# Expert phase: the six output row-tiles spread over four PSUM banks with adjusted tensor/vector waits, and the semaphore declarations regrouped and renamed

A Trainium2 kernel in raw Bass, reviewed for correctness before it was run.

## The reference

~~~python
import numpy as np
import jax
import jax.numpy as jnp
def _softmax(x, axis=-1):
    return jax.nn.softmax(x, axis=axis)
def _gelu(x):
    return jax.nn.gelu(x, approximate=True)
def _silu(x):
    return jax.nn.silu(x)
def _sigmoid(x):
    return jax.nn.sigmoid(x)
def _layernorm(x, axis=-1, eps=1e-05):
    m = jnp.mean(x, axis=axis, keepdims=True)
    v = jnp.var(x, axis=axis, keepdims=True)
    return (x - m) / jnp.sqrt(v + eps)
def _scatter_add(tgt, idx, src, axis=0):
    return tgt.at[idx].add(src)
def _segment_sum(src, seg, n):
    return jax.ops.segment_sum(src, seg, n)
kernel_name = 'mk_early_fusion_d1_tok_img1024_r4_8daf4b'
def setup_inputs(seed: int=0):
    np.random.seed(seed)
    _w = jnp.asarray
    def _rec_inputs():
        import jax
        import jax.numpy as jnp
        _rk = jax.random.key(seed)
        x = -0.00016672 + 0.999947 * jax.random.normal(jax.random.fold_in(_rk, 1), (32, 3, 96, 96), jnp.float32)
        txt = 0.00140885 + 1.4139 * jax.random.normal(jax.random.fold_in(_rk, 2), (32, 32, 256), jnp.float32)
        return (x, txt)
    x, txt = _rec_inputs()
    def _L0_tok_setup():
        import jax, jax.numpy as jnp
        import numpy as np
        B, C, H, W = (64, 3, 96, 96)
        P = 16
        NP = H // P * (W // P)
        PD = C * P * P
        ED = 256
        NCLS = 1
        def _layernorm(x, g, b, eps=1e-05):
            mu = jnp.mean(x, axis=-1, keepdims=True)
            var = jnp.mean(jnp.square(x - mu), axis=-1, keepdims=True)
            return (x - mu) * jax.lax.rsqrt(var + eps) * g + b
        key = jax.random.key(seed)
        ks = jax.random.split(key, 8)
        x = jax.random.normal(ks[0], (B, C, H, W), dtype=jnp.float32)
        ln1_g = jnp.ones((PD,), jnp.float32)
        ln1_b = jnp.zeros((PD,), jnp.float32)
        W_proj = jax.random.normal(ks[1], (PD, ED), jnp.float32) / np.sqrt(PD)
        b_proj = jnp.zeros((ED,), jnp.float32)
        ln2_g = jnp.ones((ED,), jnp.float32)
        ln2_b = jnp.zeros((ED,), jnp.float32)
        cls_token = jax.random.normal(ks[2], (1, NCLS, ED), jnp.float32)
        pos_emb = jax.random.normal(ks[3], (1, NP + NCLS, ED), jnp.float32)
        return {'x': x, 'ln1_g': ln1_g, 'ln1_b': ln1_b, 'W_proj': W_proj, 'b_proj': b_proj, 'ln2_g': ln2_g, 'ln2_b': ln2_b, 'cls_token': cls_token, 'pos_emb': pos_emb}
    _L0_tok_all = _L0_tok_setup()
    _L0_tok_in = {k: v for k, v in _L0_tok_all.items() if k in ('ln1_g', 'ln1_b', 'W_proj', 'b_proj', 'ln2_g', 'ln2_b', 'cls_token', 'pos_emb')}
    del _L0_tok_all
    def _L0_attn_setup():
        import jax, jax.numpy as jnp
        import numpy as np
        B, S, D = (2, 512, 256)
        H, P = (16, 64)
        NUM_OUT = 256
        key = jax.random.key(seed)
        ks = jax.random.split(key, 9)
        sc = 0.05
        return {'x': jax.random.normal(ks[0], (B, S, D), jnp.float32), 'q_w': jax.random.normal(ks[1], (H, P, D), jnp.float32) * sc, 'q_b': jax.random.normal(ks[2], (H, 1, P), jnp.float32) * sc, 'k_w': jax.random.normal(ks[3], (H, P, D), jnp.float32) * sc, 'k_b': jax.random.normal(ks[4], (H, 1, P), jnp.float32) * sc, 'v_w': jax.random.normal(ks[5], (H, P, D), jnp.float32) * sc, 'v_b': jax.random.normal(ks[6], (H, 1, P), jnp.float32) * sc, 'l_w': jax.random.normal(ks[7], (NUM_OUT, P * H), jnp.float32) * sc, 'l_b': jax.random.normal(ks[8], (1, NUM_OUT), jnp.float32) * sc}
    _L0_attn_all = _L0_attn_setup()
    _L0_attn_in = {k: v for k, v in _L0_attn_all.items() if k in ('q_w', 'q_b', 'k_w', 'k_b', 'v_w', 'v_b', 'l_w', 'l_b')}
    del _L0_attn_all
    def _L0_ffn_setup():
        import jax, jax.numpy as jnp
        import numpy as np
        import math
        N_EXP = 8
        TOP_K = 2
        CAPACITY_FACTOR = 1.25
        def _capacity(num_tokens):
            cap = math.floor(TOP_K * CAPACITY_FACTOR * num_tokens / N_EXP)
            cap += cap % 2
            return int(cap)
        key = jax.random.key(seed)
        k1, k2, k3, k4 = jax.random.split(key, 4)
        B, C, d = (4, 256, 256)
        x = jax.random.normal(k1, (B, C, d), dtype=jnp.float32)
        w_g = jax.random.normal(k2, (d, N_EXP), dtype=jnp.float32) * 0.02
        c_fc = jax.random.normal(k3, (N_EXP, d, 4 * d), dtype=jnp.float32) * 0.02
        c_proj = jax.random.normal(k4, (N_EXP, 4 * d, d), dtype=jnp.float32) * 0.02
        return {'x': x, 'w_g': w_g, 'c_fc': c_fc, 'c_proj': c_proj}
    _L0_ffn_all = _L0_ffn_setup()
    _L0_ffn_in = {k: v for k, v in _L0_ffn_all.items() if k in ('w_g', 'c_fc', 'c_proj')}
    del _L0_ffn_all
    return {'x': x, 'txt': txt, 'L0_tok_ln1_g': _L0_tok_in['ln1_g'], 'L0_tok_ln1_b': _L0_tok_in['ln1_b'], 'L0_tok_W_proj': _L0_tok_in['W_proj'], 'L0_tok_b_proj': _L0_tok_in['b_proj'], 'L0_tok_ln2_g': _L0_tok_in['ln2_g'], 'L0_tok_ln2_b': _L0_tok_in['ln2_b'], 'L0_tok_cls_token': _L0_tok_in['cls_token'], 'L0_tok_pos_emb': _L0_tok_in['pos_emb'], 'L0_attn_q_w': _L0_attn_in['q_w'], 'L0_attn_q_b': _L0_attn_in['q_b'], 'L0_attn_k_w': _L0_attn_in['k_w'], 'L0_attn_k_b': _L0_attn_in['k_b'], 'L0_attn_v_w': _L0_attn_in['v_w'], 'L0_attn_v_b': _L0_attn_in['v_b'], 'L0_attn_l_w': _L0_attn_in['l_w'], 'L0_attn_l_b': _L0_attn_in['l_b'], 'L0_ffn_w_g': _L0_ffn_in['w_g'], 'L0_ffn_c_fc': _L0_ffn_in['c_fc'], 'L0_ffn_c_proj': _L0_ffn_in['c_proj']}
def reference(x, txt, L0_tok_ln1_g, L0_tok_ln1_b, L0_tok_W_proj, L0_tok_b_proj, L0_tok_ln2_g, L0_tok_ln2_b, L0_tok_cls_token, L0_tok_pos_emb, L0_attn_q_w, L0_attn_q_b, L0_attn_k_w, L0_attn_k_b, L0_attn_v_w, L0_attn_v_b, L0_attn_l_w, L0_attn_l_b, L0_ffn_w_g, L0_ffn_c_fc, L0_ffn_c_proj):
    import jax
    import jax.numpy as jnp
    def _L0_tok_ref(x, ln1_g, ln1_b, W_proj, b_proj, ln2_g, ln2_b, cls_token, pos_emb):
        import jax, jax.numpy as jnp
        import numpy as np
        B, C, H, W = (64, 3, 96, 96)
        P = 16
        NP = H // P * (W // P)
        PD = C * P * P
        ED = 256
        NCLS = 1
        def _layernorm(x, g, b, eps=1e-05):
            mu = jnp.mean(x, axis=-1, keepdims=True)
            var = jnp.mean(jnp.square(x - mu), axis=-1, keepdims=True)
            return (x - mu) * jax.lax.rsqrt(var + eps) * g + b
        b = x.shape[0]
        h, w = (H // P, W // P)
        patches = x.reshape(b, C, h, P, w, P)
        patches = patches.transpose(0, 2, 4, 3, 5, 1).reshape(b, h * w, P * P * C)
        z = _layernorm(patches, ln1_g, ln1_b)
        z = jnp.einsum('bnp,pe->bne', z, W_proj) + b_proj
        z = _layernorm(z, ln2_g, ln2_b)
        cls = jnp.broadcast_to(cls_token, (b, NCLS, ED))
        z = jnp.concatenate([cls, z], axis=1)
        z = z + pos_emb
        return z
    def _L0_attn_ref(x, q_w, q_b, k_w, k_b, v_w, v_b, l_w, l_b):
        import jax, jax.numpy as jnp
        import numpy as np
        B, S, D = (2, 512, 256)
        H, P = (16, 64)
        NUM_OUT = 256
        q = jnp.einsum('bsd,hpd->bhsp', x, q_w) + q_b
        k = jnp.einsum('bsd,hpd->bhsp', x, k_w) + k_b
        v = jnp.einsum('bsd,hpd->bhsp', x, v_w) + v_b
        scores = jnp.einsum('bhqp,bhkp->bhqk', q, k) / jnp.sqrt(jnp.float32(P))
        attn = jax.nn.softmax(scores, axis=2)
        ctx = jnp.einsum('bhqk,bhkp->bqhp', attn, v)
        concat = ctx.reshape(ctx.shape[0], ctx.shape[1], H * P)
        out = concat @ l_w.T + l_b
        return out
    def _L0_ffn_ref(x, w_g, c_fc, c_proj):
        import jax, jax.numpy as jnp
        import numpy as np
        import math
        N_EXP = 8
        TOP_K = 2
        CAPACITY_FACTOR = 1.25
        def _capacity(num_tokens):
            cap = math.floor(TOP_K * CAPACITY_FACTOR * num_tokens / N_EXP)
            cap += cap % 2
            return int(cap)
        B, C, d = x.shape
        T = B * C
        cap = _capacity(T)
        xt = x.reshape(T, d)
        logits = xt @ w_g
        top_v, top_i = jax.lax.top_k(logits, TOP_K)
        full = jnp.full_like(logits, -jnp.inf)
        full = full.at[jnp.arange(T)[:, None], top_i].set(top_v)
        probs = jax.nn.softmax(full, axis=-1)
        exp_mask = jax.nn.one_hot(top_i, N_EXP, dtype=jnp.int32)
        exp_mask = jnp.transpose(exp_mask, (1, 0, 2))
        exp_rank = jnp.cumsum(exp_mask.reshape(TOP_K * T, N_EXP), axis=0) - 1
        exp_rank = exp_rank.reshape(TOP_K, T, N_EXP)
        exp_mask = exp_mask * (exp_rank < cap).astype(jnp.int32)
        exp_rank = jnp.sum(exp_mask * exp_rank, axis=-1)
        exp_weights = exp_mask.astype(x.dtype) * probs[None]
        rank_oh = jax.nn.one_hot(exp_rank, cap, dtype=x.dtype)
        cb_weight = jnp.einsum('kte,ktc->tec', exp_weights, rank_oh)
        sec_mask = (cb_weight != 0).astype(x.dtype)
        exp_batches = jnp.einsum('tec,td->ecd', sec_mask, xt)
        h = jax.nn.gelu(jnp.einsum('ecd,edf->ecf', exp_batches, c_fc), approximate=False)
        exp_out = jnp.einsum('ecf,efd->ecd', h, c_proj)
        out = cb_weight.reshape(T, N_EXP * cap) @ exp_out.reshape(N_EXP * cap, d)
        return out.reshape(B, C, d)
    h = _L0_tok_ref(x, L0_tok_ln1_g, L0_tok_ln1_b, L0_tok_W_proj, L0_tok_b_proj, L0_tok_ln2_g, L0_tok_ln2_b, L0_tok_cls_token, L0_tok_pos_emb)
    h = jnp.concatenate([h, txt], axis=1)
    h = h + _L0_attn_ref(_layernorm(h, axis=-1), L0_attn_q_w, L0_attn_q_b, L0_attn_k_w, L0_attn_k_b, L0_attn_v_w, L0_attn_v_b, L0_attn_l_w, L0_attn_l_b)
    h = h + _L0_ffn_ref(_layernorm(h, axis=-1), L0_ffn_w_g, L0_ffn_c_fc, L0_ffn_c_proj)
    return h
_drawn_inputs = setup_inputs
def setup_inputs(seed=0):
    import zlib
    import numpy as np
    out = dict(_drawn_inputs(seed))
    spreads = {'L0_tok_ln1_g': (1.0, 0.2),
     'L0_tok_ln1_b': (0.0, 0.1),
     'L0_tok_b_proj': (0.0, 0.1),
     'L0_tok_ln2_g': (1.0, 0.2),
     'L0_tok_ln2_b': (0.0, 0.1)}
    factors = {'L0_attn_q_b': 8.0, 'L0_attn_k_b': 7.643}
    for name, (base, spread) in spreads.items():
        noise = np.random.default_rng([zlib.crc32(name.encode()), seed]).standard_normal(out[name].shape)
        drawn = base * np.exp(spread * noise) if base else spread * noise
        out[name] = jnp.asarray(drawn.astype(out[name].dtype))
    for name, factor in factors.items():
        out[name] = (out[name] * factor).astype(out[name].dtype)
    return out
~~~

## The kernel before

This version passed the check below.

Parts that the change does not touch are left out, as marked.

~~~python
from contextlib import ExitStack
import concourse.bass as bass
from concourse import mybir
F32 = mybir.dt.float32
F32R = mybir.dt.float32r
BF16 = mybir.dt.bfloat16
I32 = mybir.dt.int32
U32 = mybir.dt.uint32
ALU = mybir.AluOpType
ACT = mybir.ActivationFunctionType
AX = mybir.AxisListType.X
BATCH, SEQ, D = 32, 69, 256
NPATCH, NTXT, PD = 36, 32, 768
HEADS, HD = 16, 64
NEXP, FF, TOPK = 8, 1024, 2
TOKENS = BATCH * SEQ
CAP = TOPK * 5 * TOKENS // (4 * NEXP)
CAP += CAP % 2
EPS = 1e-5
SCALE = HD ** -0.5
KD = D // 128
KP = PD // 128
KF = FF // 128
PAIRS = HEADS // 2
PT = BATCH * NPATCH // 128
PIECES = range(2, 8)
PIECE = 3 * HEADS * HD // len(PIECES)
BPG = 4
GROUPS = BATCH // BPG
GT = BPG * SEQ
TPG = 3
TR = GT // TPG
TILES = GROUPS * TPG
NQKV = 3 * PAIRS
START = [*range(8), *range(16, 20), *range(8, 16), *range(20, NQKV)]
UNITS = 2 * BPG
UH = HEADS // 2
UP = UH // 2
ROW = D + 1 + NEXP
NSLOT = NEXP * CAP
XR = CAP // 6
XT = CAP // XR
HALVES = ((0, CAP // 2 + CAP // 2 % 2), (CAP // 2 + CAP // 2 % 2, CAP))
CHOICES = TOPK * NEXP
PICKS = 11
PLACED = 5
FOUND = 4
FAR = 1 << 20
# ... lines 49 to 58 left out
POS_RUNS = runs(0, 1 + NPATCH)
PATCH_RUNS = runs(1, NPATCH)
TEXT_RUNS = runs(1 + NPATCH, NTXT)
# ... lines 62 to 106 left out
def program(nc, patches, txt, ln1_g, ln1_b, w_proj, b_proj, ln2_g, ln2_b, cls, pos,
            w_qkv, b_qkv, w_l, b_l, w_g, c_fc, c_proj, ident_in, out):
    USE = bank_uses()
    z_dram = nc.dram_tensor("patch_rows", (PT * 128, D), F32, kind="Internal").ap()
    slots_dram = nc.dram_tensor("slot_rows", (TOPK * NSLOT, ROW), F32, kind="Internal").ap()
    ctx = ExitStack()
    with ctx:
        def sb(name, shape, dt=F32, stack=ctx):
            return stack.enter_context(nc.sbuf_tensor(name, shape, dt))
        def sem(name):
            return ctx.enter_context(nc.semaphore(name))
        pair = [ctx.enter_context(nc.psum_tensor(f"pair{i}", [128, 2, 512], F32)) for i in range(2)]
        shared = [ctx.enter_context(nc.psum_tensor(f"shared{i}", [128, 512], F32)) for i in range(2)]
        vt_ps = ctx.enter_context(nc.psum_tensor("vt_ps", [128, 512], F32))
        ct_ps = ctx.enter_context(nc.psum_tensor("ct_ps", [128, 512], F32))
# ... lines 122 to 216 left out
            raw_pj = sb("raw_pj", [128, KF, D], F32, cmem)
            fc_hi = sb("fc_hi", [128, KD, FF], F32R, cmem)
            fc_lo = sb("fc_lo", [128, KD, FF], F32R, cmem)
            pj_hi = sb("pj_hi", [128, KF, D], F32R, cmem)
            pj_lo = sb("pj_lo", [128, KF, D], F32R, cmem)
            xe_hi = sb("xe_hi", [128, KD, CAP], F32R, cmem)
            xe_lo = sb("xe_lo", [128, KD, CAP], F32R, cmem)
            act_f = [sb(f"act_f{i}", [128, CAP], F32, cmem) for i in range(2)]
            act_hi = sb("act_hi", [128, KF, CAP], F32R, cmem)
            act_lo = sb("act_lo", [128, KF, CAP], F32R, cmem)
            xg = [sb("xg0", [XR, XT, ROW], F32, cmem), xg1]
            yrow = [sb(f"yrow{i}", [XR, XT, D], F32, cmem) for i in range(2)]
        s_const, s_wp, s_gain, s_small, s_wll = (sem(n) for n in ("s_const", "s_wp", "s_gain", "s_small", "s_wll"))
        s_wql = [sem(f"s_wql{i}") for i in range(2)]
        s_patch = [sem(f"s_patch{i}") for i in range(2)]
        s_pos, s_ident, s_wq_lo2 = (sem(n) for n in ("s_pos", "s_ident", "s_wq_lo2"))
        s_a_rs, s_a_nb, s_z_rs, s_n_rs, s_m_rs, s_half = (sem(n) for n in ("s_a_rs", "s_a_nb", "s_z_rs", "s_n_rs", "s_m_rs", "s_half"))
        s_class, s_text = sem("s_class"), sem("s_text")
        s_zdma = [sem(f"s_zdma{i}") for i in range(2)]
        s_rows = [sem(f"s_rows{i}") for i in range(2)]
        s_a_ln, s_pn, s_pT, s_pT_hi, s_pT_lo, s_z, s_z1, s_zn, s_zrow, s_wp_hi, s_wp_lo, s_b1w, s_bw, s_zb = (
            sem(n) for n in ("s_a_ln", "s_pn", "s_pT", "s_pT_hi", "s_pT_lo", "s_z", "s_z1", "s_zn", "s_zrow",
                             "s_wp_hi", "s_wp_lo", "s_b1w", "s_bw", "s_zb"))
        s_z_ln, s_zmul = sem("s_z_ln"), sem("s_zmul")
        s_wq_hi, s_wq_lo, s_wl_hi, s_wl_lo = (sem(n) for n in ("s_wq_hi", "s_wq_lo", "s_wl_hi", "s_wl_lo"))
        s_full = [sem(f"s_full{i}") for i in range(2)]
        s_free = [sem(f"s_free{i}") for i in range(2)]
        s_h, s_n_ln, s_xn, s_xT_hi, s_xT_lo, s_qkv = (sem(n) for n in ("s_h", "s_n_ln", "s_xn", "s_xT_hi", "s_xT_lo", "s_qkv"))
        s_vt, s_score, s_top, s_sub, s_exp, s_zs, s_zi, s_val, s_ctx, s_c_hi, s_c_lo = (
            sem(n) for n in ("s_vt", "s_score", "s_top", "s_sub", "s_exp", "s_zs", "s_zi", "s_val", "s_ctx", "s_c_hi", "s_c_lo"))
        s_yT, s_h2, s_m_ln, s_x2, s_x2T, s_logit, s_h2_out = (
            sem(n) for n in ("s_yT", "s_h2", "s_m_ln", "s_x2", "s_x2T", "s_logit", "s_h2_out"))
        s_masks, s_pick, s_place, s_found, s_found_ix, s_chosen, s_rank, s_gap, s_egap, s_prob, s_x2c, s_fill, s_sent = (
            sem(n) for n in ("s_masks", "s_pick", "s_place", "s_found", "s_found_ix", "s_chosen", "s_rank", "s_gap", "s_egap",
                             "s_prob", "s_x2c", "s_fill", "s_sent"))
        s_pool = sem("s_pool")
        s_fcl, s_pjl, s_fc_hi, s_fc_lo, s_pj_hi, s_pj_lo = (
            sem(n) for n in ("s_fcl", "s_pjl", "s_fc_hi", "s_fc_lo", "s_pj_hi", "s_pj_lo"))
        s_xg = [sem(f"s_xg{i}") for i in range(2)]
        s_xe, s_xe_hi, s_xe_lo, s_mid, s_gelu, s_act_hi, s_act_lo, s_y, s_yrow, s_added = (
            sem(n) for n in ("s_xe", "s_xe_hi", "s_xe_lo", "s_mid", "s_gelu", "s_act_hi", "s_act_lo", "s_y", "s_yrow", "s_added"))
        def use(kind, step, shift, c):
            bank = USE[(kind, step.i + shift, c)][0]
            return bank, lambda i: USE[(kind, i + shift, c)][1]
        def f32(ap):
            return ap.bitcast(F32)
        def piece(st, shift=0):
            c = st.of(lambda i: (i + shift - 2) * PIECE)
            return slice(c, c + PIECE) if st.k is None else bass.ds(c, PIECE)
        every = rows[:, :, :].rearrange("p (g t) d -> p t g d", t=TPG)
        block = ctx.enter_context(nc.Block())
        @block.sync
        def _(sp):
            sp.dma_start(patch[0], patches[0]).then_inc(s_patch[0], 16)
            sp.dma_start(g1_sb[:, :], ln1_g).then_inc(s_gain, 16)
            sp.dma_start(b1_sb[:, :], ln1_b).then_inc(s_gain, 16)
            sp.dma_start(wp_raw, w_proj.rearrange("(k p) n -> p k n", p=128)).then_inc(s_wp, 16)
            sp.dma_start(ident[:, :], ident_in).then_inc(s_ident, 16)
            sp.dma_start(patch[1], patches[1]).then_inc(s_patch[1], 16)
            sp.dma_start(g2_sb[:, :], ln2_g.broadcast_to([128, D])).then_inc(s_small, 16)
            sp.dma_start(b2_sb[:, :], ln2_b.broadcast_to([128, D])).then_inc(s_small, 16)
            sp.dma_start(zb_sb[:, :], b_proj.broadcast_to([128, D])).then_inc(s_small, 16)
            sp.dma_start(bq_sb[:, :], b_qkv).then_inc(s_const, 16)
            sp.dma_start(bl_sb[:, :], b_l).then_inc(s_const, 16)
            sp.dma_start(wg_sb[:, :, :], w_g.rearrange("(k p) n -> p k n", p=128)).then_inc(s_const, 16)
            txt_seq = txt.rearrange("(g b) s d -> b s g d", b=BPG)
            def load_rows(st, shift):
# ... lines 284 to 292 left out
            def stage_a(st):
                if st.i + 1 in PIECES:
                    wait_apart(sp, s_wq_hi, st, lambda i: i - 2)
                    w = piece(st, 1)
                    sp.dma_start(wq_raw[:, :, w], w_qkv.rearrange("(k p) n -> p k n", p=128)[:, :, w])\
                      .then_inc(s_wql[(st.i + 1) % 2], 16)
                if st.i + 2 < PT:
                    wait_apart(sp, s_pT, st, lambda i: i + 1)
                    j = st.of(lambda i: i + 2)
                    sp.dma_start(patch[st.i % 2], patches[bass.ds(j, 1), :, :].rearrange("o p n -> (o p) n"))\
                      .then_inc(s_patch[st.i % 2], 16)
                if st.i == 0:
                    sp.dma_start(wl_raw, w_l.rearrange("(k p) n -> p k n", p=128)).then_inc(s_wll, 16)
                if st.i == 1:
                    for b in range(BPG):
                        t, r = divmod(b * SEQ, TR)
                        sp.dma_start(every[r:r + 1, t, :, :], cls.unsqueeze(1).broadcast_to([1, GROUPS, D]))\
                          .then_inc(s_class, 16)
                if st.i == 2:
                    for b, n, r, t, m in TEXT_RUNS:
                        sp.dma_start(every[r:r + m, t, :, :], txt_seq[b, n:n + m, :, :]).then_inc(s_text, 16)
                if PT - 2 <= st.i <= PT:
                    load_rows(Step(st.i), 2 - PT)
                if st.i >= 2:
                    j = st.of(lambda i: i - 2)
                    wait_apart(sp, s_zrow, st, lambda i: i - 1)
                    sp.dma_start(z_dram[bass.ds(j * 128, 128), :], z_row[st.i % 2][:, :]).then_inc(s_zdma[st.i % 2], 16)
            sweep(sp, stage_a, PT + 2, 3, 4, 2)
            out_tile = out.rearrange("(t p) d -> p t d", p=TR)
            def stage_b(st):
                if st.i + 3 < GROUPS:
                    load_rows(st, 3)
                if st.i == 0:
                    sp.wait_ge(s_pool, 3)
                    slots = slots_dram.rearrange("(k e t p) n -> e p k t n", k=TOPK, e=NEXP, p=XR)
                    for e in range(NEXP):
                        for k in range(TOPK):
                            sp.dma_start(slots[e, :, k, :, :], xg[1][:, :, :]).then_inc(s_fill, 16)
                g = st.of(lambda i: i)
                wait_apart(sp, s_h2, st, lambda i: i + 1)
                sp.dma_start(out_tile[:, bass.ds(g * TPG, TPG), :], h2[:, :, :]).then_inc(s_h2_out, 16)
            sweep(sp, stage_b, GROUPS, 1, 3, 2)
            def load_fc(e):
                sp.dma_start(raw_fc[:, :, :], c_fc[e].rearrange("o (k p) n -> p (o k) n", p=128)).then_inc(s_fcl, 16)
            def load_pj(e):
                sp.dma_start(raw_pj[:, :, :], c_proj[e].rearrange("o (k p) n -> p (o k) n", p=128)).then_inc(s_pjl, 16)
# ... lines 339 to 345 left out
                if st.i + 1 < NEXP:
                    nxt = st.of(lambda i: i + 1)
                    wait_apart(sp, s_fc_lo, st, lambda i: 4 * (i + 1))
                    load_fc(bass.ds(nxt, 1))
                    wait_apart(sp, s_pj_lo, st, lambda i: 4 * (i + 1))
                    load_pj(bass.ds(nxt, 1))
            sweep(sp, stage_d, NEXP, 1, 1, 2)
            sp.wait_ge(s_h2_out, 16 * GROUPS)
            sp.wait_ge(s_added, 16 * XT * NEXP)
        @block.gpsimd
        def _(pool):
            pool.memset(half[:, :], -0.5).then_inc(s_half, 1)
            pool.memset(pos_sb[:, :, :], 0.0).then_inc(s_pool, 1)
            pool.memset(xg[1][:, :, :], 0.0).then_inc(s_pool, 1)
            pool.wait_ge(s_pool, 2)
            pool.memset(xg[1][:, :, D:D + 1].bitcast(I32), FAR).then_inc(s_pool, 1)
            pool.memset(ones[:, :], 1.0).then_inc(s_masks, 1)
            pool.memset(tri[:, :], 1.0).then_inc(s_masks, 1)
            pool.memset(minus1[:, :], -1.0).then_inc(s_masks, 1)
            pool.wait_ge(s_masks, 3)
            pool.affine_select(out=tri[:, :], in_=tri[:, :], compare_op=ALU.is_gt, fill=0.0, base=0,
                               pattern=[[1, TR]], channel_multiplier=-1).then_inc(s_masks, 1)
            pool.iota(carry[:, :], pattern=[[NSLOT, TOPK], [CAP, NEXP]], base=0, channel_multiplier=0,
                      allow_small_or_imprecise_dtypes=True).then_inc(s_masks, 1)
            pool.iota(expert[:, :, :], pattern=[[0, TPG], [1, NEXP]], base=0, channel_multiplier=0,
                      allow_small_or_imprecise_dtypes=True).then_inc(s_masks, 1)
            pool.iota(limit[:, :, :, :], pattern=[[0, TPG], [NSLOT, TOPK], [CAP, NEXP]], base=CAP, channel_multiplier=0,
                      allow_small_or_imprecise_dtypes=True).then_inc(s_masks, 1)
            pool.iota(place_of[:, :, :], pattern=[[CAP, NEXP], [XR, XT]], base=0, channel_multiplier=1,
                      allow_small_or_imprecise_dtypes=True).then_inc(s_masks, 1)
            pool.iota(ids[:, :, :], pattern=[[TR, TILES], [0, 1]], base=0, channel_multiplier=1).then_inc(s_masks, 1)
            def root(rs, st, ready, f, done):
                wait(pool, ready, st, f)
                pool.tensor_tensor(rs, rs, half[0:rs.shape[0], 0:rs.shape[1]], ALU.pow).then_inc(done, 1)
            def add_positions(st, shift):
                g = st.of(lambda i: i + shift)
                wait(pool, s_rows[(st.i + shift) % 2], st, lambda i: 16 * len(PATCH_RUNS) * ((i + shift) // 2 + 1))
                r = rows[:, g * TPG:(g + 1) * TPG, 0:D] if st.k is None else rows[:, bass.ds(g * TPG, TPG), 0:D]
                pool.tensor_tensor(r, r, pos_sb[:, :, :], ALU.add).then_inc(s_h, 1)
            def root_patches(st, shift):
                root(a_rs[:, :], st, s_a_ln, lambda i: 3 * (i + shift + 1), s_a_rs)
                pool.tensor_tensor(a_nb[:, :], a_mv[:, 0:1], minus1[:, 0:1], ALU.mult).then_inc(s_a_nb, 1)
                wait(pool, s_a_nb, st, lambda i: 2 * (i + shift) + 1)
                wait(pool, s_a_rs, st, lambda i: i + shift + 1)
                pool.tensor_tensor(a_nb[:, :], a_nb[:, :], a_rs[:, :], ALU.mult).then_inc(s_a_nb, 1)
            def root_in(st, shift):
                root(n_rs[:, :], st, s_n_ln, lambda i: 3 * (i + shift + 1), s_n_rs)
            def stage_a(st):
                if st.i == PT - 1:
                    pool.wait_ge(s_pos, 16 * len(POS_RUNS))
                    pool.wait_ge(s_class, 16 * BPG)
                    pool.wait_ge(s_text, 16 * len(TEXT_RUNS))
                    add_positions(Step(0), 0)
                if st.i == PT:
# ... lines 400 to 402 left out
                if st.i >= 2:
                    p = st.i % 2
                    wait(pool, s_zn, st, lambda i: i - 1)
                    pool.tensor_tensor(z_row[p][:, :], z_row[p][:, :], g2_sb[:, :], ALU.mult).then_inc(s_zmul, 1)
                    wait(pool, s_zmul, st, lambda i: i - 1)
                    pool.tensor_tensor(z_row[p][:, :], z_row[p][:, :], b2_sb[:, :], ALU.add).then_inc(s_zrow, 1)
                if 1 <= st.i <= PT:
                    root(z_rs[:, :], st, s_z_ln, lambda i: 3 * i, s_z_rs)
                if st.i in PIECES:
                    w = piece(st)
                    wait(pool, s_wq_hi, st, lambda i: i - 1)
                    pool.tensor_tensor(wq_lo[:, 0, w], wq_raw[:, 0, w], f32(wq_hi[:, 0, w]), ALU.subtract)\
                        .then_inc(s_wq_lo, 1)
            pool.wait_ge(s_half, 1)
            pool.wait_ge(s_masks, 3)
            root_patches(Step(0), 0)
            for _, n, r, t, m in POS_RUNS:
                pool.dma_start(pos_sb[r:r + m, t, :], pos[n:n + m, :]).then_inc(s_pos, 16)
            pool.wait_ge(s_small, 48)
            sweep(pool, stage_a, PT + 2, 3, 4, 2)
            def root_mid(st, shift):
                if st.i + shift >= 1:
                    wait_apart(pool, s_sent, st, lambda i: 16 * TOPK * TPG * (i + shift))
                root(m_rs[:, :], st, s_m_ln, lambda i: 3 * (i + shift + 1), s_m_rs)
                g = st.of(lambda i: i + shift)
                t = slice(g * TPG, (g + 1) * TPG) if st.k is None else bass.ds(g * TPG, TPG)
                pool.tensor_copy(sent[:, :, D:D + 1].bitcast(I32), ids[:, t, :]).then_inc(s_x2c, 1)
            def weigh(st, shift):
                def before(n):
                    wait(pool, s_prob, st, lambda i: 6 * (i + shift) + n)
                wait(pool, s_pick, st, lambda i: PICKS * (i + shift + 1))
                pool.tensor_tensor(gap[:, :], best[:, 1, :], best[:, 0, :], ALU.subtract).then_inc(s_gap, 1)
                wait(pool, s_egap, st, lambda i: i + shift + 1)
                pool.tensor_tensor(denom[:, :], e_gap[:, :], minus1[0:TR, :], ALU.subtract).then_inc(s_prob, 1)
                before(1)
                pool.tensor_tensor(prob[:, 0, :], denom[:, :], minus1[0:TR, :], ALU.pow).then_inc(s_prob, 1)
                before(2)
                pool.tensor_tensor(prob[:, 1, :], prob[:, 0, :], e_gap[:, :], ALU.mult).then_inc(s_prob, 1)
                before(3)
                for k in range(TOPK):
                    pool.tensor_tensor(part[:, k, :, :], chosen[:, :, k, :],
                                       prob[:, k, :].unsqueeze(2).broadcast_to([TR, TPG, NEXP]), ALU.mult).then_inc(s_prob, 1)
                before(5)
                pool.tensor_tensor(sent[:, :, D + 1:], part[:, 0, :, :], part[:, 1, :, :], ALU.add).then_inc(s_prob, 1)
            def send(st, shift):
                wait(pool, s_prob, st, lambda i: 6 * (i + shift + 1))
                wait(pool, s_place, st, lambda i: PLACED * (i + shift + 1))
                wait(pool, s_x2c, st, lambda i: i + shift + 1)
                wait(pool, s_x2, st, lambda i: i + shift + 1)
                if st.k is not None:
                    pool.nop(nofuse=True)
                for k in range(TOPK):
                    for t in range(TPG):
                        pool.indirect_dma_start(slots_dram,
                                                bass.IndirectOffsetOnAxis(ap=slot_ix[:, t, k:k + 1].bitcast(U32), axis=0),
                                                sent[:, t, :], None, bounds_check=TOPK * NSLOT - 1, oob_is_err=False)\
                            .then_inc(s_sent, 16)
            def stage_b(st):
                if st.i + 1 < GROUPS:
                    root_in(st, 1)
# ... lines 463 to 469 left out
                if st.i == 0:
                    pool.wait_ge(s_masks, 9)
                if st.i == 1:
                    pool.wait_ge(s_fill, 16 * TOPK * NEXP)
            add_positions(Step(0), 1)
            sweep(pool, stage_b, GROUPS, 2, 2, 2)
# ... lines 476 to 479 left out
            def fetch(st, shift):
                p = (st.i + shift) % 2
                wait_apart(pool, s_found_ix, st, lambda i: i + shift + 1)
                for t in range(XT):
                    pool.indirect_dma_start(xg[p][:, t, :], None, slots_dram,
                                            bass.IndirectOffsetOnAxis(ap=found_ix[p][:, t:t + 1].bitcast(U32), axis=0),
                                            bounds_check=TOPK * NSLOT - 1, oob_is_err=False).then_inc(s_xg[p], 16)
            pool.wait_ge(s_sent, 16 * TOPK * TILES)
            fetch(Step(0), 0)
            def stage_d(st):
                p = st.i % 2
                wait(pool, s_added, st, lambda i: 16 * XT * i)
                if st.i == 0:
                    pool.wait_ge(s_h2_out, 16 * GROUPS)
                if st.i + 1 < NEXP:
                    fetch(st, 1)
                for t in range(XT):
                    wait_apart(pool, s_yrow, st, lambda i: XT * i + t + 1)
                    pool.indirect_dma_start(out, bass.IndirectOffsetOnAxis(ap=xg[p][:, t, D:D + 1].bitcast(U32), axis=0),
                                            yrow[p][:, t, :], None, bounds_check=TOKENS - 1, oob_is_err=False,
# ... lines 500 to 502 left out
        def _(act):
            def norm_patches_end(st, shift):
                p = (st.i + shift) % 2
                wait(act, s_a_nb, st, lambda i: 2 * (i + shift + 1))
                act.activation(patch[p], patch[p], ACT.Identity, scale=a_rs[:, 0:1], bias=a_nb[:, 0:1]).then_inc(s_pn, 1)
            norm_patches_end(Step(0), 0)
            act.wait_ge(s_gain, 32)
            act.wait_ge(s_wp, 16)
            for k in range(KP):
                act.activation(wp_hi[:, k, :], wp_raw[:, k, :], ACT.Copy, scale=g1_sb[:, k:k + 1]).then_inc(s_wp_hi, 1)
            def stage_a(st):
                if st.i < PT:
                    p = st.i % 2
                    wait(act, s_pT, st, lambda i: i + 1)
                    wait(act, s_z, st, lambda i: i - 1)
                    for h in range(2):
                        act.activation(pT_hi[p][:, 3 * h:3 * h + 3, :],
                                       pair[p][:, h, 0:384].rearrange("p (k n) -> p k n", k=3), ACT.Copy)\
                            .then_inc(s_pT_hi, 1)
                if st.i in PIECES:
                    w = piece(st)
                    wait(act, s_wql[st.i % 2], st, lambda i: 16 * (i // 2))
                    act.activation(wq_hi[:, :, w], wq_raw[:, :, w], ACT.Copy).then_inc(s_wq_hi, 1)
                if st.i + 1 < PT:
                    norm_patches_end(st, 1)
                if st.i in (PT - 1, PT):
                    act.wait_ge(s_wll, 16)
                    w = slice((st.i - PT + 1) * 4, (st.i - PT + 2) * 4)
                    act.activation(wl_hi[:, w, :], wl_raw[:, w, :], ACT.Copy).then_inc(s_wl_hi, 1)
            sweep(act, stage_a, PT + 2, 3, 4, 2)
            def put_qkv(st, shift, c):
# ... lines 534 to 537 left out
            def put_xT(st, shift):
                for c in range(KD):
                    bank, nth = use("xt", st, shift, c)
                    wait(act, s_full[bank], st, nth)
                    act.activation(xT_hi[:, c, :], shared[bank][:, 0:GT], ACT.Copy).then_inc(s_xT_hi, 1)
            def put_exp(st, u):
                n = lambda i: UNITS * i + u + 1
# ... lines 545 to 637 left out
        def _(dve):
# ... lines 639 to 834 left out
            def place(st, shift):
# ... lines 836 to 852 left out
                dve.tensor_reduce(slot_f[:, :, :], over[:, :, :].rearrange("p t (k e) -> p t k e", e=NEXP), AX, ALU.add)\
                    .then_inc(s_place, 1)
                before(4)
                wait(dve, s_m_rs, st, lambda i: i + shift + 1)
                dve.tensor_copy(slot_ix[:, :, :], slot_f[:, :, :]).then_inc(s_place, 1)
                wait(dve, s_free[bank], st, nth)
            low_xT(Step(0), 0)
            low_wl(1)
            take_max(Step(0), 0)
            def stage_b(st):
                more, before = st.i + 1 < GROUPS, st.i >= 1
                for u in range(UNITS):
                    if u == 0 and st.i == 0:
                        dve.wait_ge(s_masks, 9)
                    if u == 0 and more:
                        norm_in(st, 1)
# ... lines 869 to 905 left out
            dve.scalar_tensor_tensor(shift_by[:, :], limit[:, 0, 0, :], float(NSLOT - CAP), carry[:, 0:NEXP],
                                     ALU.add, ALU.subtract).then_inc(s_found, 1)
            dve.tensor_tensor(second[:, :, :], place_of[:, :, :], begin, ALU.is_ge).then_inc(s_found, 1)
            dve.wait_ge(s_found, 2)
            dve.tensor_tensor(second[:, :, :], second[:, :, :], shift_by[:, :].unsqueeze(2).broadcast_to([XR, NEXP, XT]),
                              ALU.mult).then_inc(s_found, 1)
            dve.wait_ge(s_found, 3)
            dve.tensor_tensor(found[:, :, :], second[:, :, :], place_of[:, :, :], ALU.add).then_inc(s_found, 1)
            dve.wait_ge(s_found, FOUND)
            def index(st, shift):
                e = st.of(lambda i: i + shift)
                src = found[:, e, :] if st.k is None else found[:, bass.ds(e, 1), :].rearrange("p o t -> p (o t)")
                dve.tensor_copy(found_ix[(st.i + shift) % 2][:, :], src).then_inc(s_found_ix, 1)
            index(Step(0), 0)
            def low_fc(st, shift, q):
# ... lines 921 to 934 left out
            for q in range(4):
                low_fc(Step(0), 0, q)
            for c in range(KD):
                low_xe(Step(0), 0, c)
            def stage_d(st):
                p = st.i % 2
                col = D + 1 + st.of(lambda i: i)
                if st.i + 1 < NEXP:
                    index(st, 1)
                def put_y(t):
                    wait(dve, s_y, st, lambda i: XT * i + t + 1)
                    w = xg[p][:, t, col:col + 1] if st.k is None else xg[p][:, t, bass.ds(col, 1)]
                    dve.tensor_scalar(yrow[p][:, t, :], shared[t % 2][0:XR, 0:D], w, None, ALU.mult).then_inc(s_yrow, 1)
                for f in range(KF):
                    wait(dve, s_gelu, st, lambda i: KF * i + f + 1)
                    if f == 0:
                        wait(dve, s_y, st, lambda i: XT * i)
                    dve.tensor_copy(act_hi[:, f, :], act_f[f % 2][:, :]).then_inc(s_act_hi, 1)
                    wait(dve, s_act_hi, st, lambda i: KF * i + f + 1)
                    dve.tensor_tensor(act_lo[:, f, :], act_f[f % 2][:, :], f32(act_hi[:, f, :]), ALU.subtract)\
                        .then_inc(s_act_lo, 1)
                    if f < 4:
                        low_pj(st, f)
                more = st.i + 1 < NEXP
                for t in range(XT // 2):
# ... lines 960 to 968 left out
                for t in range(4, XT):
                    put_y(t)
                wait(dve, s_added, st, lambda i: 16 * XT * i)
                if st.k is not None:
                    dve.nop(nofuse=True)
            sweep(dve, stage_d, NEXP, 1, 1, 2)
        @block.tensor
        def _(pe):
            def three(dst, terms, first=True, last=True):
                for n, (l_hi, l_lo, r_hi, r_lo) in enumerate(terms):
                    pe.matmul(dst, l_hi, r_hi, start=(first and n == 0), stop=False)
# ... lines 980 to 982 left out
            def turn_patches(st, shift):
                p = (st.i + shift) % 2
                wait(pe, s_pn, st, lambda i: i + shift + 1)
                wait(pe, s_pT_lo, st, lambda i: 2 * (i + shift - 1))
                for k in range(KP):
                    done = pe.transpose(pair[p][:, k // 3, k % 3 * 128:(k % 3 + 1) * 128],
                                        patch[p][:, k * 128:(k + 1) * 128], ident[:, :])
                done.then_inc(s_pT, 1)
            def project(st):
                p = st.i % 2
                wait(pe, s_pT_lo, st, lambda i: 2 * (i + 1))
                wait(pe, s_z1, st, lambda i: i - 1)
                three(shared[p][:, 0:D], [(pT_hi[p][:, k, :], pT_lo[p][:, k, :], wp_hi[:, k, :], wp_lo[:, k, :])
                                          for k in range(KP)]).then_inc(s_z, 1)
            pe.wait_ge(s_ident, 16)
            turn_patches(Step(0), 0)
            pe.wait_ge(s_b1w, 1)
            pe.wait_ge(s_wp, 16)
            for k in range(KP):
                done = pe.matmul(vt_ps[:, 0:D], b1_wide[:, k, :], wp_raw[:, k, :], start=(k == 0), stop=(k == KP - 1))
            done.then_inc(s_bw, 1)
            pe.wait_ge(s_wp_lo, KP)
            def stage_a(st):
                if st.i + 1 < PT:
# ... lines 1007 to 1022 left out
            def turn_x(st, shift, blocks=range(KD)):
                wait(pe, s_xn, st, lambda i: i + shift + 1)
                for c in blocks:
                    bank = free(st, "xt", shift, c)
# ... lines 1027 to 1030 left out
            def project_qkv(st, shift, c):
                if c == 0:
                    wait(pe, s_xT_lo, st, lambda i: KD * (i + shift + 1))
                bank = free(st, "qkv", shift, c)
                w = slice(c * 128, (c + 1) * 128)
# ... lines 1036 to 1082 left out
            def turn_x2(st, shift):
                wait(pe, s_x2, st, lambda i: i + shift + 1)
                for c in range(KD):
                    bank = free(st, "x2t", shift, c)
# ... lines 1087 to 1098 left out
            def count(st, shift):
                wait(pe, s_chosen, st, lambda i: i + shift + 1)
                bank = free(st, "rank", shift, 0)
                for t in range(TPG):
# ... lines 1103 to 1108 left out
                done.then_inc(s_full[bank], 1)
            pe.wait_ge(s_z1, PT)
            pe.wait_ge(s_zb, 1)
            turn_x(Step(0), 0)
            pe.wait_ge(s_wq_lo, len(PIECES))
            pe.wait_ge(s_wq_lo2, len(PIECES))
            for n, c in enumerate(START):
                project_qkv(Step(0), 0, c)
                if n == 9:
                    score(Step(0), 0)
            pe.wait_ge(s_const, 48)
            pe.wait_ge(s_wl_lo, 2)
            pe.wait_ge(s_masks, 5)
            def stage_b(st):
                more, before = st.i + 1 < GROUPS, st.i >= 1
# ... lines 1124 to 1156 left out
            def turn_slots(st, shift, c):
                p = (st.i + shift) % 2
                wait(pe, s_xg[p], st, lambda i: 16 * XT * ((i + shift) // 2 + 1))
                for h in range(2):
                    n = 2 * c + h
                    wait(pe, s_xe_lo, st, lambda i: 2 * KD * (i + shift) + n - 1)
                    for t in range(3):
                        done = pe.transpose((vt_ps, ct_ps)[h][:, t * XR:(t + 1) * XR],
                                            xg[p][:, 3 * h + t, c * 128:(c + 1) * 128], ident[0:XR, 0:XR])
                    done.then_inc(s_xe, 1)
            for c in range(KD):
                turn_slots(Step(0), 0, c)
            def multiply(st, t, blocks):
                r = slice(t * XR, (t + 1) * XR)
                return three(shared[t % 2][0:XR, 0:D],
                             [(act_hi[:, f, r], act_lo[:, f, r], pj_hi[:, f, :], pj_lo[:, f, :]) for f in blocks],
                             first=blocks[0] == 0, last=blocks[-1] == KF - 1)
            def stage_d(st):
                wait(pe, s_xe_lo, st, lambda i: 2 * KD * (i + 1))
                wait(pe, s_fc_lo, st, lambda i: 4 * (i + 1))
                for f in range(KF):
                    wait(pe, s_gelu, st, lambda i: KF * i + f - 1)
                    w = slice(f * 128, (f + 1) * 128)
                    for h, (a, b) in enumerate(HALVES):
                        done = three(pair[f % 2][:, h, 0:b - a],
                                     [(fc_hi[:, k, w], fc_lo[:, k, w], xe_hi[:, k, a:b], xe_lo[:, k, a:b]) for k in range(KD)])
                    done.then_inc(s_mid, 1)
                wait(pe, s_pj_lo, st, lambda i: 4 * (i + 1))
                for t in range(2):
                    wait(pe, s_yrow, st, lambda i: XT * i + t - 1)
                for f in range(KF):
                    wait(pe, s_act_lo, st, lambda i: KF * i + f + 1)
                    for t in range(2):
                        done = multiply(st, t, range(f, f + 1))
                        if f == KF - 1:
                            done.then_inc(s_y, 1)
                for t in range(2, XT):
                    if t in (3, 4) and st.i + 1 < NEXP:
                        turn_slots(st, 1, t - 3)
                    wait(pe, s_yrow, st, lambda i: XT * i + t - 1)
                    multiply(st, t, range(KF)).then_inc(s_y, 1)
            sweep(pe, stage_d, NEXP, 1, 1, 2)
def kernel(x, txt, L0_tok_ln1_g, L0_tok_ln1_b, L0_tok_W_proj, L0_tok_b_proj, L0_tok_ln2_g, L0_tok_ln2_b,
           L0_tok_cls_token, L0_tok_pos_emb, L0_attn_q_w, L0_attn_q_b, L0_attn_k_w, L0_attn_k_b,
           L0_attn_v_w, L0_attn_v_b, L0_attn_l_w, L0_attn_l_b, L0_ffn_w_g, L0_ffn_c_fc, L0_ffn_c_proj):
    import numpy as np
    import concourse.bacc as bacc
    from concourse.bass_utils import run_bass_kernel_spmd
    def blocks(w):
        return np.asarray(w).reshape(PAIRS, 128, -1)
    side = 96 // 16
    p = np.asarray(x).reshape(BATCH, 3, side, 16, side, 16).transpose(0, 2, 4, 3, 5, 1)
# ... lines 1209 to 1223 left out
    for name, a in inputs.items():
        arrays[name] = np.ascontiguousarray(a)
        args[name] = nc.dram_tensor(name, arrays[name].shape, mybir.dt.from_np(arrays[name].dtype), kind="ExternalInput").ap()
    out = nc.dram_tensor("out", (TOKENS, D), F32, kind="ExternalOutput").ap()
# ... lines 1228 to 1231 left out
~~~

## The change

In the expert phase the second product makes six row-tiles of 115 slots per expert, and until now these alternated between two PSUM banks. The change adds a table, `y_banks`, that puts tiles 2 and 3 into the two banks of `pair[0]`, which are idle once the last GELU has been read. The tensor engine can then run up to four tiles ahead of the vector engine's weighting pass. The semaphore declarations are regrouped by topic, unused ones are dropped, and `s_pool` and `s_x2c` become `s_zeros` and `s_ids`.

~~~diff
--- before.py
+++ after.py
@@ -225,37 +225,35 @@
             act_hi = sb("act_hi", [128, KF, CAP], F32R, cmem)
             act_lo = sb("act_lo", [128, KF, CAP], F32R, cmem)
             xg = [sb("xg0", [XR, XT, ROW], F32, cmem), xg1]
             yrow = [sb(f"yrow{i}", [XR, XT, D], F32, cmem) for i in range(2)]
-        s_const, s_wp, s_gain, s_small, s_wll = (sem(n) for n in ("s_const", "s_wp", "s_gain", "s_small", "s_wll"))
+        s_const, s_wp, s_gain, s_small, s_wll, s_pos, s_ident, s_class, s_text = (
+            sem(n) for n in ("s_const", "s_wp", "s_gain", "s_small", "s_wll", "s_pos", "s_ident", "s_class", "s_text"))
         s_wql = [sem(f"s_wql{i}") for i in range(2)]
         s_patch = [sem(f"s_patch{i}") for i in range(2)]
-        s_pos, s_ident, s_wq_lo2 = (sem(n) for n in ("s_pos", "s_ident", "s_wq_lo2"))
-        s_a_rs, s_a_nb, s_z_rs, s_n_rs, s_m_rs, s_half = (sem(n) for n in ("s_a_rs", "s_a_nb", "s_z_rs", "s_n_rs", "s_m_rs", "s_half"))
-        s_class, s_text = sem("s_class"), sem("s_text")
         s_zdma = [sem(f"s_zdma{i}") for i in range(2)]
         s_rows = [sem(f"s_rows{i}") for i in range(2)]
-        s_a_ln, s_pn, s_pT, s_pT_hi, s_pT_lo, s_z, s_z1, s_zn, s_zrow, s_wp_hi, s_wp_lo, s_b1w, s_bw, s_zb = (
-            sem(n) for n in ("s_a_ln", "s_pn", "s_pT", "s_pT_hi", "s_pT_lo", "s_z", "s_z1", "s_zn", "s_zrow",
-                             "s_wp_hi", "s_wp_lo", "s_b1w", "s_bw", "s_zb"))
-        s_z_ln, s_zmul = sem("s_z_ln"), sem("s_zmul")
-        s_wq_hi, s_wq_lo, s_wl_hi, s_wl_lo = (sem(n) for n in ("s_wq_hi", "s_wq_lo", "s_wl_hi", "s_wl_lo"))
+        s_zeros, s_half, s_masks, s_a_rs, s_a_nb, s_z_rs, s_n_rs, s_m_rs = (
+            sem(n) for n in ("s_zeros", "s_half", "s_masks", "s_a_rs", "s_a_nb", "s_z_rs", "s_n_rs", "s_m_rs"))
+        s_a_ln, s_pn, s_pT, s_pT_hi, s_pT_lo, s_z, s_z1, s_z_ln, s_zn, s_zmul, s_zrow = (
+            sem(n) for n in ("s_a_ln", "s_pn", "s_pT", "s_pT_hi", "s_pT_lo", "s_z", "s_z1", "s_z_ln", "s_zn", "s_zmul", "s_zrow"))
+        s_wp_hi, s_wp_lo, s_wq_hi, s_wq_lo, s_wq_lo2, s_wl_hi, s_wl_lo, s_b1w, s_bw, s_zb = (
+            sem(n) for n in ("s_wp_hi", "s_wp_lo", "s_wq_hi", "s_wq_lo", "s_wq_lo2", "s_wl_hi", "s_wl_lo", "s_b1w", "s_bw", "s_zb"))
         s_full = [sem(f"s_full{i}") for i in range(2)]
         s_free = [sem(f"s_free{i}") for i in range(2)]
-        s_h, s_n_ln, s_xn, s_xT_hi, s_xT_lo, s_qkv = (sem(n) for n in ("s_h", "s_n_ln", "s_xn", "s_xT_hi", "s_xT_lo", "s_qkv"))
+        s_h, s_n_ln, s_xn, s_xT_hi, s_xT_lo = (sem(n) for n in ("s_h", "s_n_ln", "s_xn", "s_xT_hi", "s_xT_lo"))
         s_vt, s_score, s_top, s_sub, s_exp, s_zs, s_zi, s_val, s_ctx, s_c_hi, s_c_lo = (
             sem(n) for n in ("s_vt", "s_score", "s_top", "s_sub", "s_exp", "s_zs", "s_zi", "s_val", "s_ctx", "s_c_hi", "s_c_lo"))
-        s_yT, s_h2, s_m_ln, s_x2, s_x2T, s_logit, s_h2_out = (
-            sem(n) for n in ("s_yT", "s_h2", "s_m_ln", "s_x2", "s_x2T", "s_logit", "s_h2_out"))
-        s_masks, s_pick, s_place, s_found, s_found_ix, s_chosen, s_rank, s_gap, s_egap, s_prob, s_x2c, s_fill, s_sent = (
-            sem(n) for n in ("s_masks", "s_pick", "s_place", "s_found", "s_found_ix", "s_chosen", "s_rank", "s_gap", "s_egap",
-                             "s_prob", "s_x2c", "s_fill", "s_sent"))
-        s_pool = sem("s_pool")
+        s_h2, s_h2_out, s_m_ln, s_x2 = (sem(n) for n in ("s_h2", "s_h2_out", "s_m_ln", "s_x2"))
+        s_pick, s_place, s_found, s_found_ix, s_chosen, s_rank, s_gap, s_egap, s_prob, s_ids, s_fill, s_sent = (
+            sem(n) for n in ("s_pick", "s_place", "s_found", "s_found_ix", "s_chosen", "s_rank", "s_gap", "s_egap",
+                             "s_prob", "s_ids", "s_fill", "s_sent"))
         s_fcl, s_pjl, s_fc_hi, s_fc_lo, s_pj_hi, s_pj_lo = (
             sem(n) for n in ("s_fcl", "s_pjl", "s_fc_hi", "s_fc_lo", "s_pj_hi", "s_pj_lo"))
         s_xg = [sem(f"s_xg{i}") for i in range(2)]
         s_xe, s_xe_hi, s_xe_lo, s_mid, s_gelu, s_act_hi, s_act_lo, s_y, s_yrow, s_added = (
             sem(n) for n in ("s_xe", "s_xe_hi", "s_xe_lo", "s_mid", "s_gelu", "s_act_hi", "s_act_lo", "s_y", "s_yrow", "s_added"))
+        y_banks = [shared[0], shared[1], pair[0][:, 0, :], pair[0][:, 1, :], shared[0], shared[1]]
         def use(kind, step, shift, c):
             bank = USE[(kind, step.i + shift, c)][0]
             return bank, lambda i: USE[(kind, i + shift, c)][1]
         def f32(ap):
@@ -322,9 +320,9 @@
             def stage_b(st):
                 if st.i + 3 < GROUPS:
                     load_rows(st, 3)
                 if st.i == 0:
-                    sp.wait_ge(s_pool, 3)
+                    sp.wait_ge(s_zeros, 3)
                     slots = slots_dram.rearrange("(k e t p) n -> e p k t n", k=TOPK, e=NEXP, p=XR)
                     for e in range(NEXP):
                         for k in range(TOPK):
                             sp.dma_start(slots[e, :, k, :, :], xg[1][:, :, :]).then_inc(s_fill, 16)
@@ -354,12 +352,12 @@
             sp.wait_ge(s_added, 16 * XT * NEXP)
         @block.gpsimd
         def _(pool):
             pool.memset(half[:, :], -0.5).then_inc(s_half, 1)
-            pool.memset(pos_sb[:, :, :], 0.0).then_inc(s_pool, 1)
-            pool.memset(xg[1][:, :, :], 0.0).then_inc(s_pool, 1)
-            pool.wait_ge(s_pool, 2)
-            pool.memset(xg[1][:, :, D:D + 1].bitcast(I32), FAR).then_inc(s_pool, 1)
+            pool.memset(pos_sb[:, :, :], 0.0).then_inc(s_zeros, 1)
+            pool.memset(xg[1][:, :, :], 0.0).then_inc(s_zeros, 1)
+            pool.wait_ge(s_zeros, 2)
+            pool.memset(xg[1][:, :, D:D + 1].bitcast(I32), FAR).then_inc(s_zeros, 1)
             pool.memset(ones[:, :], 1.0).then_inc(s_masks, 1)
             pool.memset(tri[:, :], 1.0).then_inc(s_masks, 1)
             pool.memset(minus1[:, :], -1.0).then_inc(s_masks, 1)
             pool.wait_ge(s_masks, 3)
@@ -425,9 +423,9 @@
                     wait_apart(pool, s_sent, st, lambda i: 16 * TOPK * TPG * (i + shift))
                 root(m_rs[:, :], st, s_m_ln, lambda i: 3 * (i + shift + 1), s_m_rs)
                 g = st.of(lambda i: i + shift)
                 t = slice(g * TPG, (g + 1) * TPG) if st.k is None else bass.ds(g * TPG, TPG)
-                pool.tensor_copy(sent[:, :, D:D + 1].bitcast(I32), ids[:, t, :]).then_inc(s_x2c, 1)
+                pool.tensor_copy(sent[:, :, D:D + 1].bitcast(I32), ids[:, t, :]).then_inc(s_ids, 1)
             def weigh(st, shift):
                 def before(n):
                     wait(pool, s_prob, st, lambda i: 6 * (i + shift) + n)
                 wait(pool, s_pick, st, lambda i: PICKS * (i + shift + 1))
@@ -446,9 +444,9 @@
                 pool.tensor_tensor(sent[:, :, D + 1:], part[:, 0, :, :], part[:, 1, :, :], ALU.add).then_inc(s_prob, 1)
             def send(st, shift):
                 wait(pool, s_prob, st, lambda i: 6 * (i + shift + 1))
                 wait(pool, s_place, st, lambda i: PLACED * (i + shift + 1))
-                wait(pool, s_x2c, st, lambda i: i + shift + 1)
+                wait(pool, s_ids, st, lambda i: i + shift + 1)
                 wait(pool, s_x2, st, lambda i: i + shift + 1)
                 if st.k is not None:
                     pool.nop(nofuse=True)
                 for k in range(TOPK):
@@ -943,9 +941,9 @@
                     index(st, 1)
                 def put_y(t):
                     wait(dve, s_y, st, lambda i: XT * i + t + 1)
                     w = xg[p][:, t, col:col + 1] if st.k is None else xg[p][:, t, bass.ds(col, 1)]
-                    dve.tensor_scalar(yrow[p][:, t, :], shared[t % 2][0:XR, 0:D], w, None, ALU.mult).then_inc(s_yrow, 1)
+                    dve.tensor_scalar(yrow[p][:, t, :], y_banks[t][0:XR, 0:D], w, None, ALU.mult).then_inc(s_yrow, 1)
                 for f in range(KF):
                     wait(dve, s_gelu, st, lambda i: KF * i + f + 1)
                     if f == 0:
                         wait(dve, s_y, st, lambda i: XT * i)
@@ -1167,16 +1165,18 @@
             for c in range(KD):
                 turn_slots(Step(0), 0, c)
             def multiply(st, t, blocks):
                 r = slice(t * XR, (t + 1) * XR)
-                return three(shared[t % 2][0:XR, 0:D],
+                return three(y_banks[t][0:XR, 0:D],
                              [(act_hi[:, f, r], act_lo[:, f, r], pj_hi[:, f, :], pj_lo[:, f, :]) for f in blocks],
                              first=blocks[0] == 0, last=blocks[-1] == KF - 1)
             def stage_d(st):
                 wait(pe, s_xe_lo, st, lambda i: 2 * KD * (i + 1))
                 wait(pe, s_fc_lo, st, lambda i: 4 * (i + 1))
                 for f in range(KF):
                     wait(pe, s_gelu, st, lambda i: KF * i + f - 1)
+                    if f == 0:
+                        wait(pe, s_yrow, st, lambda i: XT * i - 2)
                     w = slice(f * 128, (f + 1) * 128)
                     for h, (a, b) in enumerate(HALVES):
                         done = three(pair[f % 2][:, h, 0:b - a],
                                      [(fc_hi[:, k, w], fc_lo[:, k, w], xe_hi[:, k, a:b], xe_lo[:, k, a:b]) for k in range(KD)])
@@ -1192,9 +1192,10 @@
                             done.then_inc(s_y, 1)
                 for t in range(2, XT):
                     if t in (3, 4) and st.i + 1 < NEXP:
                         turn_slots(st, 1, t - 3)
-                    wait(pe, s_yrow, st, lambda i: XT * i + t - 1)
+                    if t >= 4:
+                        wait(pe, s_yrow, st, lambda i: XT * i + t - 3)
                     multiply(st, t, range(KF)).then_inc(s_y, 1)
             sweep(pe, stage_d, NEXP, 1, 1, 2)
 def kernel(x, txt, L0_tok_ln1_g, L0_tok_ln1_b, L0_tok_W_proj, L0_tok_b_proj, L0_tok_ln2_g, L0_tok_ln2_b,
            L0_tok_cls_token, L0_tok_pos_emb, L0_attn_q_w, L0_attn_q_b, L0_attn_k_w, L0_attn_k_b,
~~~

## The check

The check is the build for the chip, then a run in the instruction-level simulator with its race detector on. The run must end, and the outputs must be finite and agree with the reference within bounds. The ways it can end:

A. it passes
B. a data race: two accesses to the same memory (SBUF, PSUM or DRAM) that nothing orders, a PSUM bank conflict among them
C. a semaphore race: a wait that different increments can meet, or an increment or clear that is not ordered with a wait and can change what the wait sees
D. deadlock or hang: instructions wait on each other for ever, whether the build finds the cycle, the simulator stops, or the run times out
E. NaN or inf turns up in an output or on the way
F. wrong values: finite, but they differ from the reference by more than the check allows
G. a read of memory that was never written or still holds another tile's data, or an access out of bounds
H. the build refuses the kernel: no space, an operand or instruction that the hardware rules do not allow, or a check of the builder such as low-precision accumulation
I. the chip stops the program with an error

## The review, before the run

Sizes: TOKENS = 2208, CAP = 690, XR = 115, XT = 6, KF = 8. PSUM holds two `pair` tensors of two banks each, two `shared`, `vt_ps` and `ct_ps`, eight banks in all. No new PSUM is allocated.

**`pair[0]`, GELU input to y tile (least trusted place).** PE now writes tiles 2 and 3 into `pair[0]` with no wait directly in front. ACT last reads `pair[0]` for f = 6.
- Before tile 2, PE has passed `wait(pe, s_act_lo, st, lambda i: KF * i + f + 1)` with f = 7, so `s_act_lo` >= 8i+8.
- DVE makes that increment after `wait(dve, s_gelu, ...)` >= 8i+8, so all eight GELU reads are finished.
- The order runs ACT to DVE to PE. The passing version already orders `fc_hi` (ACT) before PE only through DVE's increments, `s_fc_lo` among them, so a chain of this kind is accepted.

**`pair[0]`, y tile to the next expert's first product.** At f = 0 PE overwrites both halves. DVE reads tiles 2 and 3 as the third and fourth `s_yrow` increments of expert i-1, which bring the count to 6(i-1)+4 = 6i-2. The new wait is `XT * i - 2`, which is exact. For i = 0 it is -2; `turn_patches(Step(0), 0)` already passes -2 to `wait`. In the loop the first value is 4.

**`shared[0]` and `shared[1]`.**
- Tile 4 reuses tile 0's bank. `XT * i + t - 3` gives 6i+1, so `put_y(0)` is done.
- Tile 5 gets 6i+2, so `put_y(1)` is done.
- The next expert's tiles 0 and 1 wait for 6(i+1)-1 = 6i+5 and 6i+6, which are `put_y(4)` and `put_y(5)`. These waits are unchanged and still right.

**Bank conflicts.** Tiles 2 and 3 lie in different banks, so DVE reading one while PE writes the other is legal. When tile 2 starts, ACT has no read of `pair` outstanding. `turn_slots` touches only `vt_ps` and `ct_ps`, ordered by `s_xe_lo`, not by the dropped `s_yrow` waits.

**Deadlock.** At every point PE's cumulative demand on `s_yrow` is at most the old one. The old tile 5 asked for 6i+4; the new tile 5 asks for 6i+2, and the next f = 0 asks for the same 6i+4. No wait elsewhere is strengthened, so no new cycle can close, whatever the omitted DVE lines do between `put_y` calls.

**Lost orderings.** `act_hi` and `act_lo` are protected by DVE's `s_y` >= 6i. `yrow` and `xg` reuse goes through `s_added`. None of these needs PE's dropped waits.

**Counts and consumers.** `s_y` still rises once per tile in tile order, 0 to 5. `put_y(t)` waits for 6i+t+1 and reads the same `y_banks[t]` that `multiply` writes.

**Accumulation.** Tiles 2 and 3 run `three` with `blocks = range(KF)`, so `start` is set on the first matmul and clears stale written-bits of that bank. The following f = 0 group also starts afresh. Every element read, [0:115, 0:256], has been written.

**Shapes and access patterns.** `pair[0][:, 0, :]` drops the middle dimension, as `pair[p][:, h, 0:384]` already does. Slicing a view again is existing practice with `patch[p][:, ...]`. 256 fp32 columns fit in one bank.

**Waits in front of one matmul.** Four now precede the first matmul. The old code already had four in a row (`s_pj_lo`, two `s_yrow`, `s_act_lo`).

**Semaphore regrouping.** Each tuple matches its names in order and length. Every old name survives except `s_qkv`, `s_yT`, `s_x2T`, `s_logit`, `s_x2c` and `s_pool`. The visible uses of the last two are all renamed. The first four have no visible use; `xt`, `qkv`, `x2t` and `rank` traffic goes through `s_full` and `s_free`. A leftover use in an omitted line would be a name error at build, the one suspicion that the shown text closes only by inference.

**Numerics.** The products, their order and the splits are unchanged.

Chances: A 92%, B 3%, C 0.5%, D 1%, E 0.5%, F 0.5%, G 0.5%, H 1.5%, I 0.5%.

Forecast: A

## The result

The version passed the check.

## Which parts matter

Each of these was run through the same check:

- the change without its part at lines 1179 to 1196 (from `w = slice(f * 128, (f + 1) * 128)`) of the kernel before: passed the check

## Why

**GELU input to y tile in `pair[0]`.** The activation engine reads `pair[0]` for f = 0, 2, 4 and 6 of each expert. The tensor engine reaches tile 2 only after `wait(pe, s_act_lo, st, lambda i: KF * i + f + 1)` with f = 7, a count of 8i+8. The vector engine makes that increment after its own wait for `s_gelu` at 8i+8. All eight GELU reads are therefore over before tiles 2 and 3 are written. This holds without any wait directly in front of tile 2.

**y tile to the next expert's first product.** At f = 0 the tensor engine writes both halves of `pair[0]`. Tiles 2 and 3 are read by the third and fourth `s_yrow` increments of the expert before, which bring the count to 6(i-1)+4 = 6i-2. The new `wait(pe, s_yrow, st, lambda i: XT * i - 2)` asks for exactly that. With -3 the read of tile 3 would no longer be covered by this line (not run).

**The shared banks.** Tile 4 takes tile 0's bank and waits for 6i+1; tile 5 takes tile 1's bank and waits for 6i+2. The next expert's tiles 0 and 1 wait for 6i+5 and 6i+6, the reads of tiles 4 and 5. Each wait names the last reader of the bank about to be written. An offset of `t - 4` would have let tile 4 overwrite tile 0 unread as far as that line goes (not run).

**Producer and consumer.** `multiply` writes `y_banks[t]` and `put_y` reads `y_banks[t]`, with `s_y` raised once per tile in tile order. The calls of `put_y` for tiles 0 to 3 are in lines not printed; the old wait counts fit tile order. Had one side kept `shared[t % 2]`, tiles 2 and 3 would have been read from a bank that holds other data (not run). The first matmul of tiles 2 and 3 carries `start`, so the GELU input left in the bank is overwritten and not added to.

**What the run with a part left out shows.** Lines 1179 to 1196 of the kernel before hold two edits: the f = 0 wait inserted just before line 1179, and the loosened tile waits at line 1196. Without them, the new banks run with the old `XT * i + t - 1` and no wait at f = 0. That passed, and the counts agree. The old wait in front of tile 5 is 6i+4, which already covers the reads of tiles 2 and 3 before the tensor engine can reach the next expert's f = 0. The two edits therefore form one trade: the same threshold of 6i+4 moves from tile 5 to the next f = 0. The table of banks is sound under either set of waits.

**Not settled.** No run keeps the loosened tile waits and drops only the f = 0 wait. From its waits on `s_yrow` the tensor engine would then know a count of 6i+2 at that point. Whether the waits on `s_xe_lo` and `s_fc_lo` would still order the reads depends on where the vector engine makes those increments relative to tiles 2 and 3, in lines not printed. No run shows a gain in speed, and no run separates the semaphore renames from the bank change.

## On a chip

The simulator pass covers the ordering of the `pair[0]` and `shared` accesses, and the skill page "PSUM — Partial Sum Buffer" states that a real collision on a bank and quadrant raises an error and can spoil data. Nothing shown is a run on a chip, so the freer running of the tensor engine and its effect on time remain open there.

## The review in hindsight

The forecast was right. The deciding step was to count both directions of the new sharing of `pair[0]`: `s_act_lo` >= 8i+8 before tile 2, and "The new wait is `XT * i - 2`, which is exact" before the next f = 0.

The deadlock paragraph also found the relation that the later run bears out: "The old tile 5 asked for 6i+4; the new tile 5 asks for 6i+2, and the next f = 0 asks for the same 6i+4." It used this only to exclude a cycle. The same numbers show that the f = 0 wait is redundant while the old tile waits stand and carries the ordering once they are loosened, apart from any help from `s_xe_lo` or `s_fc_lo`. That is a conclusion left undrawn, not an error.

The doubt about dropped semaphore names was stated as closed by inference, which was accurate for the text printed; the pass closes it.

## What to carry to other kernels

When tiles are spread over borrowed PSUM banks, find for each bank the last reader before each new writer, in both directions of the sharing, and count the wait to that reader's increment. When waits are loosened and another is added elsewhere, write down the largest threshold the engine has passed at each point: here 6i+4 merely moved from tile 5 to the next f = 0, and the version with the earlier waits also passed. A pass with both edits removed together does not show that the added wait can be removed while the other waits stay loosened.
